# A change to a kernel

A Trainium2 kernel in raw Bass. Each change is traced through the code before it is run; then its result is given, and at the end why.

## The inputs

From the reference program:

~~~python
kernel_name = 'mk_macaron_d1_jaxref_r8_e3f896'
~~~

The reference program's inputs, by name, type and shape:

~~~text
L0_attn_x: float32 [1, 2048, 128]
L0_attn_wq: float32 [128, 128]
L0_attn_bq: float32 [128]
L0_attn_wk: float32 [128, 128]
L0_attn_bk: float32 [128]
L0_attn_wv: float32 [128, 128]
L0_attn_bv: float32 [128]
L0_attn_wo: float32 [128, 128]
L0_attn_bo: float32 [128]
L0_ffn_W_fc: float32 [512, 128]
L0_ffn_ln_w: float32 [512]
L0_ffn_ln_b: float32 [512]
L0_ffn_W_proj: float32 [128, 512]
~~~

## The kernel

This version passes the check below.

~~~python
from contextlib import ExitStack
import numpy as np
import concourse.bass as bass
from concourse import mybir
F32 = mybir.dt.float32
BF16 = mybir.dt.bfloat16
ALU = mybir.AluOpType
ACT = mybir.ActivationFunctionType
AX = mybir.AxisListType
P = 128
S = 2048
D = 128
H = 512
NH = 16
HD = D // NH
NT = S // P
CT = 4
NC = NT // CT
CS = CT * P
KH = H // P
LN_EPS = 1e-5
ABS_EPS = 1e-6
Q_PART = (0, 1, 0, 1, 2, 0)
K_PART = (0, 1, 1, 0, 0, 2)
HR = 64
R_QK = len(Q_PART) * HD
R_ALL = R_QK + 3
PAIRS = NH // 2
SCALE = float(1.0 / np.sqrt(np.float32(HD)))
TURNS = 2 * PAIRS // 2
VW = 2 * HD
VCOLS = NH * VW + 32 - VW
A_STEP = CT * NC
B_STEP = 2 * NT
QH = CS // 2
PV_LAG = 2
LEAD = 25
PRING = 16
NG = NC * PAIRS
UNITS = NG * A_STEP
CUT_AT = 2
REC_AT = 6
OUT_AT = 2
ROW_DMAS = 4
OD_DMAS = 4
LATE = {(NG - 2, 23): ("O", 0), (NG - 2, 27): ("O", 1), (NG - 2, 31): ("O", 2),
        (NG - 1, 7): ("F", 0), (NG - 1, 15): ("F", 1), (NG - 1, 23): ("F", 2)}
QSTEPS = 12
K_CUT = (9, 12)
WARM = 10
SETUP_V = 9
W_DMAS = 11
C_TILE = CT
C_TWO = 2
C_EXP = 3
C_ONE = 1
C_RING = PRING // 2
def rope_tables():
    inv = (1.0 / 10000.0 ** (np.arange(0, HD, 2, dtype=np.float32) / np.float32(HD))).astype(np.float32)
    ang = (np.arange(S, dtype=np.float32)[:, None] * inv[None, :]).astype(np.float32).astype(np.float64)
    cos = np.concatenate([np.cos(ang), np.cos(ang)], 1)
    sin = np.concatenate([-np.sin(ang), np.sin(ang)], 1)
    both = np.stack([cos, sin], 0).astype(np.float32)
    return np.ascontiguousarray(both.reshape(2, NT, P, HD).transpose(2, 0, 1, 3))
def macaron(nc, x, wq, bq, wk, bk, wv, bv, wo, bo, w_fc, ln_w, ln_b, w_proj, out):
    rope_dram = nc.inline_tensor(rope_tables(), name="rope_tables").ap()
    with ExitStack() as ctx:
        def sb(name, shape, dt=F32):
            return ctx.enter_context(nc.sbuf_tensor(name, shape, dt))
        def sem(name):
            return ctx.enter_context(nc.semaphore(name))
        ps = ctx.enter_context(nc.psum_tensor("ps", [P, 8, 512], F32))
        psb = ps[:, :, :].bitcast(BF16)
        FC, TP = 0, 7
        PR = (6, 4)
        TR = (4, 5, 6)
        A0, EXP, PO = 0, (4, 5, 7), 6
        X = sb("X", [P, NT, D])
        X1 = sb("X1", [P, NT, D])
        X2 = sb("X2", [P, NT, D])
        Y = X1
        XB = sb("XB", [P, NT, D])
        ring = sb("ring", [P, PRING, CS])
        hid = ring[:, 0:KH, :]
        sq = ring[:, KH:2 * KH, :]
        sqsum = ring[:, 2 * KH:3 * KH - 1, :]
        XT = ring[:, 3 * KH - 1, :]
        xn = sb("xn", [P, CT, D])
        st = sb("st", [P, NT, 6])
        mv = sb("mv", [P, NT, 2])
        ve = sb("ve", [P, NT])
        rs = sb("rs", [P, NT])
        mean2 = sb("mean2", [P, CT])
        msq4 = sb("msq4", [P, CT])
        var4 = sb("var4", [P, CT])
        rsh = sb("rsh", [P, CT])
        eps = sb("eps", [P, CT])
        half_neg = sb("half_neg", [P, CT])
        ident = sb("ident", [P, P])
        identb = sb("identb", [P, P], BF16)
        ones = sb("ones", [P, P])
        wfc_n = sb("wfc_n", [P, KH, D])
        wpj_n = sb("wpj_n", [P, H])
        tern = sb("tern", [P, 2, H], BF16)
        below = sb("below", [P, 2, H], BF16)
        asum = sb("asum", [P, 2])
        gam = sb("gam", [P, 2])
        thr = sb("thr", [P, 2])
        nthr = sb("nthr", [P, 2])
        WfcT = sb("WfcT", [P, H])
        WpT = sb("WpT", [P, KH, D])
        WpS = sb("WpS", [P, KH, D])
        wbar = sb("wbar", [P, D])
        WpC = sb("WpC", [P, KH, D + 1])
        lnw = sb("lnw", [P, KH])
        lnb = sb("lnb", [P, KH])
        lnbB = sb("lnbB", [P, KH, P])
        halfb = sb("halfb", [P, D])
        w_n = sb("w_n", [P, 4, D])
        WT = sb("WT", [P, 4, D])
        biasB = sb("biasB", [P, 4, D])
        rope = sb("rope", [P, 2, NT, HD])
        qk = ring[:, 4:6, :].rearrange("p n (t d) -> p n t d", t=CT)
        qc = X[:, 0:2 * CT, :].rearrange("p (n t) d -> p n t d", n=2)
        qs = X[:, 2 * CT:4 * CT, :].rearrange("p (n t) d -> p n t d", n=2)
        terms = sb("terms", [P, 2, CT, NH, HR], BF16)
        KT = sb("KT", [P, PAIRS, S], BF16)
        QT = sb("QT", [P, PAIRS, S], BF16)
        XF = QT[:, 0:2, :].rearrange("p j n -> p (j n)").bitcast(F32)
        OT = X[:, :, :].rearrange("p t d -> p (t d)")
        late_rows = terms[:, :, :, :, :].rearrange("p n t h r -> p (n t h r)").bitcast(F32)
        OD = late_rows[:, 0:4 * CS].rearrange("p (c s n) -> p c s n", c=2, s=2)
        xl = late_rows[:, 4 * CS:8 * CS].rearrange("p (c t d) -> p c t d", c=NC, t=CT)
        Vx = sb("Vx", [P, NT, VCOLS])
        mh = sb("mh", [P, 2, 2, CT, NC])
        top = sb("top", [P, 2 * CT])
        cuts = sb("cuts", [P, 2, 2 * CT])
        zeros = sb("zeros", [P, 2 * CT])
        warm_in = sb("warm_in", [P, H], BF16)
        table = sb("table", [P, 2])
        mp = sb("mp", [P, 2, 32], BF16)
        mrow = sb("mrow", [P, 2, 32], BF16)
        outT = sb("outT", [P, 2, QH])
        wo_n = sb("wo_n", [P, D])
        x_in = sem("x_in")
        w_in = sem("w_in")
        wf_in = sem("wf_in")
        ident0 = sem("ident0")
        consts = sem("consts")
        setup_v = sem("setup_v")
        setup_p = sem("setup_p")
        ln_mv = sem("ln_mv")
        ln_ve = sem("ln_ve")
        ln_rs = sem("ln_rs")
        xn_ready = sem("xn_ready")
        xt_done = sem("xt_done")
        xt_ready = sem("xt_ready")
        fc_ready = sem("fc_ready")
        h_ready = sem("h_ready")
        sq_ready = sem("sq_ready")
        hid_used = sem("hid_used")
        h_var = sem("h_var")
        h_rs = sem("h_rs")
        pr_ready = sem("pr_ready")
        x1_ready = sem("x1_ready")
        xb_ready = sem("xb_ready")
        qkv_ready = sem("qkv_ready")
        qk_ev = sem("qk_ev")
        q_step = sem("q_step")
        sin_ready = sem("sin_ready")
        terms_k = sem("terms_k")
        terms_q = sem("terms_q")
        t_done = sem("t_done")
        t_ev = sem("t_ev")
        v_set = sem("v_set")
        m_in = [[sem(f"m_in{h}_{j}") for j in range(PAIRS)] for h in range(2)]
        a_ready = sem("a_ready")
        a_free = sem("a_free")
        b_ready = sem("b_ready")
        p_ready = sem("p_ready")
        pv_done = sem("pv_done")
        po_free = sem("po_free")
        m_step = sem("m_step")
        top_ready = sem("top_ready")
        mp_ready = sem("mp_ready")
        rows_ready = sem("rows_ready")
        o_out = [[sem(f"o_out{h}_{x}") for x in range(2)] for h in range(2)]
        od_rec = sem("od_rec")
        ot_ready = sem("ot_ready")
        turned = sem("turned")
        taken = sem("taken")
        o_ready = sem("o_ready")
        y_ready = sem("y_ready")
        y_out = sem("y_out")
        block = ctx.enter_context(nc.Block())
        def row_slots(h, j, c, a):
            to = QT[HR * h + R_QK:HR * h + R_ALL, j, c * CS:(c + 1) * CS]
            return to.rearrange("r (q a n) -> r q a n", q=CT, a=4)[:, :, a, :]
        def sum_rows(h, kind, half, g):
            j, c = g % PAIRS, g // PAIRS
            r, to = 64 * h + 32 * half + HD * kind, 64 * h + HD * j
            return (OD[to:to + HD, c % 2, kind, half * QH:(half + 1) * QH], outT[r:r + HD, g % 2, :])
        def late_tiles(bank):
            return ps[:, bank, :].rearrange("p (t d) -> p t d", t=CT)
        def o_tiles(c):
            return late_tiles(A0 + c if c < NC - 1 else FC)
        def f_tiles(c):
            return late_tiles((A0 + 3, A0, A0 + 1, FC + 1)[c])
        def chunk(t, c):
            return t[:, bass.ds(c * CT, CT), :]
        @block.sync
        def _(sp):
            sp.dma_start(wfc_n[:, :, :], w_fc.rearrange("(k p) d -> p k d", p=P)).then_inc(wf_in, 16)
            sp.dma_start(wpj_n[:, :], w_proj).then_inc(wf_in, 16)
            sp.dma_start(X[:, :, :], x.rearrange("a (t p) d -> p (a t) d", p=P)).then_inc(x_in, 16)
            def rows(g):
                j, c = g % PAIRS, g // PAIRS
                sp.wait_ge(rows_ready, g + 1)
                for a in range(4):
                    sp.dma_start(row_slots(0, j, c, a), mrow[32 * a:32 * a + 3 * CT, g % 2, :])\
                        .then_inc(m_in[0][j], 16)
            def sums(g):
                sp.wait_ge(po_free, g + C_ONE + 1)
                if g >= 2 * PAIRS and g % PAIRS == 0:
                    sp.wait_ge(ot_ready, g // PAIRS - 1)
                for kind in range(2):
                    for half in range(2):
                        to, at = sum_rows(0, kind, half, g)
                        sp.dma_start(to, at).then_inc(o_out[0][g % 2], 16)
            rows(0)
            for g in range(NG):
                if g:
                    sums(g - 1)
                if g + 1 < NG:
                    rows(g + 1)
            sums(NG - 1)
            for c in range(NC):
                sp.wait_ge(y_ready, c + 1)
                sp.dma_start(out.rearrange("a (t p) d -> p (a t) d", p=P)[:, c * CT:(c + 1) * CT, :],
                             chunk(Y, c)).then_inc(y_out, 16)
            sp.wait_ge(y_out, 16 * NC)
        @block.gpsimd
        def _(pool):
            g = nc.gpsimd
            for free, credit in ((xt_done, C_ONE), (xt_ready, C_ONE), (h_ready, C_TILE), (pr_ready, C_ONE),
                                 (sq_ready, C_ONE), (hid_used, C_ONE),
                                 (x1_ready, C_TWO), (qk_ev, C_TILE), (terms_k, C_ONE), (terms_q, C_ONE),
                                 (t_done, TURNS), (t_ev, C_EXP), (p_ready, C_EXP), (pv_done, C_RING),
                                 (po_free, C_ONE)):
                pool.sem_inc(free, credit)
            g.memset(ident[:, :], 0.0)
            g.memset(identb[:, :], 0.0)
            g.memset(mp[:, :, :], 0.0).then_inc(ident0, 1)
            pool.wait_ge(ident0, 1)
            g.affine_select(out=ident[:, :], in_=ident[:, :], compare_op=ALU.not_equal, fill=1.0, base=0,
                            pattern=[[-1, P]], channel_multiplier=1)
            g.affine_select(out=identb[:, :], in_=identb[:, :], compare_op=ALU.not_equal, fill=1.0, base=0,
                            pattern=[[-1, P]], channel_multiplier=1)
            g.memset(half_neg[:, :], -0.5)
            g.memset(zeros[:, :], 0.0)
            g.memset(warm_in[:, :], 1.0)
            g.memset(eps[:, :], LN_EPS)
            g.memset(WpC[:, :, D:D + 1], 1.0)
            g.memset(ones[:, :], 1.0).then_inc(consts, 1)
            pool.wait_ge(consts, 1)
            def ln_scale(which, c, b):
                n = c + NC * which + 1
                pool.wait_ge(ln_mv, n)
                t = slice(b * CT, (b + 1) * CT)
                g.tensor_tensor(ve[:, t], mv[:, t, 1], eps[:, :], ALU.add).then_inc(ln_ve, 1)
                pool.wait_ge(ln_ve, n)
                g.tensor_tensor(rs[:, t], ve[:, t], half_neg[:, :], ALU.pow).then_inc(ln_rs, 1)
            def residual(p, c):
                g.tensor_tensor(chunk(XB, c), chunk((X, X2)[p], c),
                                halfb[:, :].unsqueeze(1).broadcast_to([P, CT, D]), ALU.add).then_inc(xb_ready, 1)
            def hidden_scale(p, c):
                pool.wait_ge(h_var, c + p * NC + 1)
                g.tensor_tensor(rsh[:, :], var4[:, :], half_neg[:, :], ALU.pow).then_inc(h_rs, 1)
            for c in range(NC):
                ln_scale(0, c, c)
            g.memset(Vx[:, :, :], 0.0).then_inc(v_set, 1)
            pool.wait_ge(v_set, 1)
            g.memset(Vx[:, :, 0:NH * VW].rearrange("p t (h n) -> p t h n", n=VW)[:, :, :, HD:VW], 1.0)
            g.memset(terms[:, 0, :, :, R_QK:HR], 0.0)
            g.memset(terms[:, 1, :, :, R_QK:HR], 1.0).then_inc(v_set, 1)
            pool.wait_ge(setup_v, SETUP_V)
            with pool.Fori(0, NC - 1) as c:
                residual(0, c)
                hidden_scale(0, c)
            ln_scale(1, 0, 0)
            residual(0, NC - 1)
            hidden_scale(0, NC - 1)
            pool.wait_ge(w_in, 16 * W_DMAS)
            def project_chunk(c, more):
                if more:
                    ln_scale(1, c + 1, 0)
                pool.wait_ge(qk_ev, c * CT + 2 * CT)
                for n in range(2):
                    x4 = qk[:, n, :, :].rearrange("p t (h d) -> p t h d", d=HD)
                    s4 = qs[:, n, :, :].rearrange("p t (h d) -> p t h d", d=HD)
                    sin = rope[:, 1, bass.ds(c * CT, CT), :].unsqueeze(2)
                    half = HD // 2
                    g.tensor_tensor(s4[:, :, :, 0:half], x4[:, :, :, half:HD],
                                    sin[:, :, :, 0:half].broadcast_to([P, CT, NH, half]), ALU.mult)
                    g.tensor_tensor(s4[:, :, :, half:HD], x4[:, :, :, 0:half],
                                    sin[:, :, :, half:HD].broadcast_to([P, CT, NH, half]), ALU.mult)\
                        .then_inc(sin_ready, 1)
                g.tensor_tensor(chunk(X2, c), chunk(X1, c),
                                biasB[:, 3, :].unsqueeze(1).broadcast_to([P, CT, D]), ALU.add).then_inc(xb_ready, 1)
            with pool.Fori(0, NC - 1) as c:
                project_chunk(c, True)
            project_chunk(NC - 1, False)
            MSTEPS = 4
            def cut_max(i):
                done = [0]
                def step(ins):
                    done[0] += 1
                    ins.then_inc(m_step, 1)
                    pool.wait_ge(m_step, i * MSTEPS + done[0])
                def by_head(t):
                    return t.rearrange("p (h q) -> p h q", h=2)
                parts = mp[:, i % 2, 0:2 * 3 * CT].rearrange("p (h r q) -> p h r q", h=2, r=3)
                whole, zero = by_head(top[:, :]), by_head(zeros[:, :])
                left, rest = by_head(cuts[:, 0, :]), by_head(cuts[:, 1, :])
                pool.wait_ge(top_ready, i + 1)
                if i >= 2:
                    pool.wait_ge(rows_ready, i - 1)
                step(g.tensor_tensor(parts[:, :, 0, :], zero, whole, ALU.subtract))
                step(g.tensor_tensor(left, whole, parts[:, :, 0, :], ALU.add))
                step(g.tensor_tensor(parts[:, :, 1, :], zero, left, ALU.subtract))
                step(g.tensor_tensor(rest, left, parts[:, :, 1, :], ALU.add))
                g.tensor_tensor(parts[:, :, 2, :], zero, rest, ALU.subtract).then_inc(mp_ready, 1)
                assert done[0] == MSTEPS
            def rows(i):
                j, c = i % PAIRS, i // PAIRS
                pool.wait_ge(rows_ready, i + 1)
                for a in range(4):
                    g.dma_start(row_slots(1, j, c, a), mrow[32 * a + 3 * CT:32 * a + 6 * CT, i % 2, :])\
                        .then_inc(m_in[1][j], 16)
            def sums(i):
                pool.wait_ge(po_free, i + C_ONE + 1)
                if i >= 2 * PAIRS and i % PAIRS == 0:
                    pool.wait_ge(ot_ready, i // PAIRS - 1)
                for kind in range(2):
                    for half in range(2):
                        to, at = sum_rows(1, kind, half, i)
                        g.dma_start(to, at).then_inc(o_out[1][i % 2], 16)
            def divide(c):
                pool.wait_ge(od_rec, c + 1)
                g.tensor_tensor(OT[:, c * CS:(c + 1) * CS], OD[:, c % 2, 0, :], OD[:, c % 2, 1, :], ALU.mult)\
                    .then_inc(ot_ready, 1)
            pool.wait_ge(t_ev, C_EXP + TURNS * NC)
            cut_max(0)
            rows(0)
            for i in range(NG):
                if i:
                    sums(i - 1)
                if i + 1 < NG:
                    cut_max(i + 1)
                    rows(i + 1)
                if i > PAIRS and i % PAIRS == 2:
                    divide(i // PAIRS - 1)
            for c in range(NC - 1):
                ln_scale(2, c, c)
                residual(1, c)
            sums(NG - 1)
            hidden_scale(1, 0)
            ln_scale(2, NC - 1, NC - 1)
            residual(1, NC - 1)
            hidden_scale(1, 1)
            hidden_scale(1, 2)
            hidden_scale(1, 3)
        @block.vector
        def _(dve):
            v = nc.vector
            def rows_of(src, c, i):
                return src[:, bass.ds(c * CT + i, 1), :].rearrange("p t d -> p (t d)")
            def row_stats(src, c, b):
                for i in range(CT):
                    v.bn_stats(st[:, b * CT + i, :], rows_of(src, c, i))
                dve.drain()
                for i in range(CT):
                    last = v.bn_aggr(mv[:, b * CT + i, :], st[:, b * CT + i, :])
                last.then_inc(ln_mv, 1)
            def norm_rows(which, src, c, b):
                dve.wait_ge(ln_rs, c + NC * which + 1)
                if which < 2:
                    dve.wait_ge(xt_done, c + NC * which + C_ONE)
                for i in range(CT):
                    last = v.tensor_scalar(xl[:, c, i, :] if which == 2 else xn[:, i, :], rows_of(src, c, i), mv[:, b * CT + i, 0:1],
                                           rs[:, b * CT + i:b * CT + i + 1], ALU.subtract, ALU.mult)
                last.then_inc(xn_ready, 1)
            chain = [0]
            def link(ins):
                chain[0] += 1
                ins.then_inc(setup_v, 1)
                dve.wait_ge(setup_v, chain[0])
            dve.wait_ge(wf_in, 32)
            natural = (wfc_n[:, :, :].rearrange("p k d -> p (k d)"), wpj_n[:, :])
            v.tensor_reduce(asum[:, 0:1], natural[0], AX.X, ALU.add, apply_absolute_value=True)
            link(v.tensor_reduce(asum[:, 1:2], natural[1], AX.X, ALU.add, apply_absolute_value=True))
            dve.wait_ge(setup_p, 1)
            link(v.tensor_scalar(gam[:, :], ps[:, TP, 0:2], 1.0 / (H * D), ABS_EPS, ALU.mult, ALU.add))
            v.tensor_scalar(thr[:, :], gam[:, :], 0.5, None, ALU.mult)
            link(v.tensor_scalar(nthr[:, :], gam[:, :], -0.5, None, ALU.mult))
            for n in range(2):
                last = v.tensor_scalar(below[:, n, :], natural[n], nthr[:, n:n + 1], None, ALU.is_lt)
            link(last)
            for n in range(2):
                last = v.scalar_tensor_tensor(tern[:, n, :], natural[n], thr[:, n:n + 1], below[:, n, :],
                                              ALU.is_gt, ALU.subtract)
            link(last)
            dve.wait_ge(x_in, 16)
            row_stats(X, 0, 0)
            dve.wait_ge(setup_p, 2)
            v.tensor_copy(WfcT[:, :], psb[:, TR[0], 0:H])
            link(v.tensor_copy(WpT[:, :, :], psb[:, TR[1], 0:H].rearrange("p (k d) -> p k d", k=KH)))
            row_stats(X, 1, 1)
            norm_rows(0, X, 0, 0)
            dve.wait_ge(w_in, 16 * W_DMAS)
            dve.wait_ge(consts, 1)
            for k in range(KH):
                v.tensor_scalar(WpS[:, k, :], WpT[:, k, :], lnw[:, k:k + 1], None, ALU.mult)
                v.tensor_scalar(lnbB[:, k, :], ones[:, :], lnb[:, k:k + 1], None, ALU.mult)
            link(v.tensor_copy(wo_n[:, :].rearrange("p (h j d) -> p h j d", h=2, j=PAIRS),
                               w_n[:, 3, :].rearrange("p (j h d) -> p h j d", j=PAIRS, h=2)))
            norm_rows(0, X, 1, 1)
            row_stats(X, 2, 2)
            row_stats(X, 3, 3)
            norm_rows(0, X, 2, 2)
            dve.wait_ge(setup_p, 3)
            v.tensor_copy(WT[:, :, :], ps[:, TR[0], :].rearrange("p (n d) -> p n d", n=4))
            v.tensor_scalar(halfb[:, :], ps[:, TR[1], 0:D], 0.5, None, ALU.mult)
            link(v.tensor_scalar(wbar[:, :], ps[:, TR[1], D:2 * D], 1.0 / H, None, ALU.mult))
            link(v.tensor_tensor(WpC[:, :, 0:D], WpS[:, :, :], wbar[:, :].unsqueeze(1).broadcast_to([P, KH, D]),
                                 ALU.subtract))
            assert chain[0] == SETUP_V, chain[0]
            norm_rows(0, X, 3, 3)
            def square(p, c, k):
                dve.wait_ge(h_ready, (c + p * NC) * KH + k + C_TILE + 1)
                v.tensor_tensor(sq[:, k, :], hid[:, k, :], hid[:, k, :], ALU.mult)
            def add_square(k):
                dve.drain()
                return v.tensor_tensor(sqsum[:, k - 1, :], sqsum[:, k - 2, :] if k > 1 else sq[:, 0, :],
                                       sq[:, k, :], ALU.add)
            def results(c):
                return ps[:, PR[c]:PR[c] + 2, 0:2 * (D + 2)].rearrange("p b (t n) -> p b t n", t=2)
            def by_bank(t):
                return t.rearrange("p (b t) -> p b t", b=2)
            def variance(p, c, parity):
                o = results(parity)
                dve.wait_ge(pr_ready, c + p * NC + C_ONE + 1)
                v.tensor_scalar(by_bank(mean2[:, :]), o[:, :, :, D], 2.0 / H, None, ALU.mult)
                v.tensor_scalar(by_bank(var4[:, :]), o[:, :, :, D + 1], 4.0 / H, 4.0 * LN_EPS, ALU.mult, ALU.add)
                dve.drain()
                v.tensor_tensor(msq4[:, :], mean2[:, :], mean2[:, :], ALU.mult)
                dve.drain()
                v.tensor_tensor(var4[:, :], var4[:, :], msq4[:, :], ALU.subtract)
                dve.drain()
                v.tensor_scalar(var4[:, :], var4[:, :], 4.0 * LN_EPS, None, ALU.max).then_inc(h_var, 1)
            def update(p, c, parity):
                o = results(parity)
                dst = (X1, Y)[p]
                dve.wait_ge(xb_ready, c + 2 * p * NC + 1)
                dve.wait_ge(h_rs, c + p * NC + 1)
                for i in range(CT):
                    last = v.scalar_tensor_tensor(rows_of(dst, c, i), o[:, i // 2, i % 2, 0:D],
                                                  rsh[:, i:i + 1], rows_of(XB, c, i), ALU.mult, ALU.add)
                last.then_inc((x1_ready, y_ready)[p], 1)
            def squares(p, c):
                for k in range(KH):
                    square(p, c, k)
                    if k:
                        last = add_square(k)
                last.then_inc(sq_ready, 1)
            def chunk_and_next(p, c, parity):
                square(p, c + 1, 0)
                variance(p, c, parity)
                square(p, c + 1, 1)
                add_square(1)
                square(p, c + 1, 2)
                add_square(2)
                update(p, c, parity)
                square(p, c + 1, 3)
                add_square(3).then_inc(sq_ready, 1)
            squares(0, 0)
            with dve.Fori(0, NC // 2 - 1) as d:
                chunk_and_next(0, 2 * d, 0)
                chunk_and_next(0, 2 * d + 1, 1)
            dve.wait_ge(x1_ready, C_TWO + 1)
            row_stats(X1, 0, 0)
            chunk_and_next(0, NC - 2, 0)
            norm_rows(1, X1, 0, 0)
            variance(0, NC - 1, 1)
            update(0, NC - 1, 1)
            dve.wait_ge(v_set, 2)
            dve.wait_ge(x1_ready, NC + C_TWO)
            def by_head(t, n):
                return t[:, n, :, :].rearrange("p t (h d) -> p (t h) d", d=HD)
            def term(n, r):
                return terms[:, n, :, :, :].rearrange("p t h r -> p (t h) r")[:, :, r * HD:(r + 1) * HD]
            def project_chunk(c, more):
                if more:
                    row_stats(X1, c + 1, 0)
                for i in range(CT):
                    dve.wait_ge(qkv_ready, c * CT + i + 1)
                    v.tensor_tensor(qk[:, :, i, :], ps[:, FC + i, 0:2 * D].rearrange("p (n d) -> p n d", n=2),
                                    biasB[:, 0:2, :], ALU.add)
                    last = v.tensor_tensor(
                        Vx[:, bass.ds(c * CT + i, 1), 0:NH * VW].rearrange("p t (h n) -> p (t h) n", n=VW)[:, :, 0:HD],
                        ps[:, FC + i, 2 * D:3 * D].rearrange("p (h n) -> p h n", n=HD),
                        biasB[:, 2, :].rearrange("p (h n) -> p h n", n=HD), ALU.add)
                    last.then_inc(qk_ev, 1)
                if more:
                    norm_rows(1, X1, c + 1, 0)
                done = [0]
                def step(ins):
                    done[0] += 1
                    ins.then_inc(q_step, 1)
                    return done[0]
                def after(n):
                    dve.wait_ge(q_step, c * QSTEPS + n)
                def cosine(n):
                    return step(v.tensor_tensor(qc[:, n, :, :].rearrange("p t (h d) -> p t h d", d=HD),
                                                qk[:, n, :, :].rearrange("p t (h d) -> p t h d", d=HD),
                                                rope[:, 0, bass.ds(c * CT, CT), :].unsqueeze(2)
                                                .broadcast_to([P, CT, NH, HD]), ALU.mult))
                def rotated(n, cos):
                    after(cos)
                    dve.wait_ge(sin_ready, 2 * c + n + 1)
                    return step(v.tensor_tensor(by_head(qk, n), by_head(qc, n), by_head(qs, n), ALU.add))
                def cut(n, r, whole, ready):
                    after(ready)
                    return step(v.tensor_copy(term(n, r), by_head(whole, n)))
                def rest(n, r, whole, ready):
                    after(ready)
                    return step(v.tensor_tensor(by_head(qc, n), by_head(whole, n), term(n, r), ALU.subtract))
                def last_part(n, r, ready):
                    after(ready)
                    return step(v.tensor_tensor(term(n, r), by_head(qc, n), term(n, 1), ALU.subtract))
                dve.wait_ge(qk_ev, c * CT + 2 * CT)
                cos_q = cosine(0)
                cos_k = cosine(1)
                q = rotated(0, cos_q)
                dve.wait_ge(t_done, c * TURNS + PAIRS // 2)
                q0 = cut(0, 0, qk, q)
                k = rotated(1, cos_k)
                left = rest(0, 0, qk, q0)
                v.tensor_copy(term(0, 2), term(0, 0))
                q1 = cut(0, 1, qc, left)
                v.tensor_copy(term(0, 5), term(0, 0))
                last_part(0, 4, q1)
                v.tensor_copy(term(0, 3), term(0, 1)).then_inc(terms_q, 1)
                dve.wait_ge(t_done, c * TURNS + TURNS)
                k0 = cut(1, 0, qk, k)
                left = rest(1, 0, qk, k0)
                k1 = cut(1, 1, qc, left)
                k2 = last_part(1, 5, k1)
                assert (k0, k2, done[0]) == (*K_CUT, QSTEPS)
            with dve.Fori(0, NC - 1) as c:
                project_chunk(c, True)
            project_chunk(NC - 1, False)
            def row_max(n):
                u = n % A_STEP
                q, kb = u % CT, u // CT
                bank = A0 + 2 * (n % 2)
                dve.wait_ge(a_ready, n + 1)
                v.tensor_reduce(mh[:, n // A_STEP % 2, :, q, kb], ps[:, bank:bank + 2, :], AX.X, ALU.max)\
                    .then_inc(a_free, 1)
            def whole_max(i):
                dve.wait_ge(a_free, (i + 1) * A_STEP)
                if i:
                    dve.wait_ge(mp_ready, i)
                v.tensor_reduce(top[:, :], mh[:, i % 2, :, :, :].rearrange("p h q n -> p (h q) n"), AX.X, ALU.max)\
                    .then_inc(top_ready, 1)
            def max_rows(i):
                dve.wait_ge(mp_ready, i + 1)
                if i >= 2:
                    for h in range(2):
                        dve.wait_ge(m_in[h][(i - 2) % PAIRS], 16 * ROW_DMAS * ((i - 2) // PAIRS + 1))
                v.transpose(mrow[:, i % 2, :], mp[:, i % 2, :]).then_inc(rows_ready, 1)
            def reciprocals(c):
                for h in range(2):
                    for x in range(2):
                        dve.wait_ge(o_out[h][x], 16 * OD_DMAS * (c + 1) * PAIRS // 2)
                v.reciprocal(OD[:, c % 2, 1, :], OD[:, c % 2, 1, :]).then_inc(od_rec, 1)
            for n in range(UNITS):
                row_max(n)
                g, u = n // A_STEP, n % A_STEP
                if u == A_STEP - 1:
                    whole_max(g)
                if g and u == CUT_AT - 1:
                    max_rows(g - 1)
                if g > PAIRS and g % PAIRS == 3 and u == REC_AT:
                    reciprocals(g // PAIRS - 1)
            max_rows(NG - 1)
            def take(c):
                dve.wait_ge(turned, c + 1)
                v.tensor_copy(XF[:, c * CS:(c + 1) * CS].rearrange("p (t d) -> p t d", t=CT), f_tiles(c)).then_inc(taken, 1)
            def output_chunk(c):
                dve.wait_ge(o_ready, c + 1)
                v.tensor_tensor(chunk(X2, c), o_tiles(c), chunk(X2, c), ALU.add).then_inc(x1_ready, 1)
                dve.wait_ge(x1_ready, c + NC + C_TWO + 1)
                row_stats(X2, c, c)
            dve.wait_ge(xb_ready, 2 * NC)
            for c in range(NC - 1):
                output_chunk(c)
            dve.wait_ge(b_ready, (NG - 4) * B_STEP)
            for c in range(NC - 1):
                norm_rows(2, X2, c, c)
                if c:
                    take(c - 1)
            take(NC - 2)
            squares(1, 0)
            reciprocals(NC - 1)
            dve.wait_ge(od_rec, NC)
            v.tensor_tensor(OT[:, (NC - 1) * CS:NC * CS], OD[:, (NC - 1) % 2, 0, :], OD[:, (NC - 1) % 2, 1, :],
                            ALU.mult).then_inc(ot_ready, 1)
            square(1, 1, 0)
            variance(1, 0, 0)
            square(1, 1, 1)
            add_square(1)
            output_chunk(NC - 1)
            square(1, 1, 2)
            add_square(2)
            update(1, 0, 0)
            square(1, 1, 3)
            add_square(3).then_inc(sq_ready, 1)
            norm_rows(2, X2, NC - 1, NC - 1)
            square(1, 2, 0)
            variance(1, 1, 1)
            take(NC - 1)
            square(1, 2, 1)
            add_square(1)
            update(1, 1, 1)
            square(1, 2, 2)
            add_square(2)
            square(1, 2, 3)
            add_square(3).then_inc(sq_ready, 1)
            square(1, 3, 0)
            variance(1, 2, 0)
            square(1, 3, 1)
            add_square(1)
            update(1, 2, 0)
            square(1, 3, 2)
            add_square(2)
            square(1, 3, 3)
            add_square(3).then_inc(sq_ready, 1)
            variance(1, NC - 1, 1)
            update(1, NC - 1, 1)
        @block.scalar
        def _(act):
            a = nc.scalar
            act.dma_start(lnw[:, :], ln_w.rearrange("(k p) -> p k", p=P), allow_slow_non_contiguous=True)\
                .then_inc(w_in, 16)
            act.dma_start(lnb[:, :], ln_b.rearrange("(k p) -> p k", p=P), allow_slow_non_contiguous=True)\
                .then_inc(w_in, 16)
            for n, w in enumerate((wq, wk, wv, wo)):
                act.dma_start(w_n[:, n, :], w).then_inc(w_in, 16)
            for n, b in enumerate((bq, bk, bv, bo)):
                act.dma_start(biasB[:, n, :], b.partition_broadcast(P)).then_inc(w_in, 16)
            act.dma_start(rope[:, :, :, :], rope_dram).then_inc(w_in, 16)
            def take_xt(slot, c, to):
                act.wait_ge(xt_done, c + NC * slot + C_ONE + 1)
                a.copy(to, ps[:, TP, :]).then_inc(xt_ready, 1)
            def gelu(p, c, k):
                act.wait_ge(fc_ready, (c + p * NC) * KH + k + 1)
                a.activation(hid[:, k, :], ps[:, FC + k, :], ACT.Gelu).then_inc(h_ready, 1)
            def take_xf(c):
                take_xt(0, c, XF[:, c * CS:(c + 1) * CS])
            def ffn(p):
                if p == 0:
                    take_xf(0)
                for k in range(KH):
                    gelu(p, 0, k)
                if p == 0:
                    for c in range(1, NC):
                        take_xf(c)
                with act.Fori(1, NC) as c:
                    act.wait_ge(hid_used, c + p * NC + C_ONE)
                    act.wait_ge(sq_ready, c + p * NC + C_ONE)
                    for k in range(KH):
                        gelu(p, c, k)
            act.wait_ge(consts, 1)
            a.activation(table[:, 0:1], half_neg[:, 0:1], ACT.Gelu)
            ffn(0)
            act.wait_ge(v_set, 2)
            def project_chunk(c, more):
                if more:
                    take_xt(1, c + 1, XT)
                tk = terms[:, 1, :, :, :].rearrange("p t h r -> p (t h) r")
                def copy_part(to, r):
                    return a.copy(tk[:, :, to * HD:(to + 1) * HD], tk[:, :, r * HD:(r + 1) * HD])
                act.wait_ge(q_step, c * QSTEPS + K_CUT[0])
                copy_part(3, 0)
                copy_part(4, 0)
                act.wait_ge(q_step, c * QSTEPS + K_CUT[1])
                copy_part(2, 1).then_inc(terms_k, 1)
                for m in range(TURNS):
                    to, e = (QT, KT)[m // 4], m % 4
                    act.wait_ge(t_done, c * TURNS + m + TURNS + 1)
                    a.copy(to[:, 2 * e:2 * e + 2, bass.ds(c * CS, CS)],
                           psb[:, TR[m % 3], :].rearrange("p (j n) -> p j n", j=2)).then_inc(t_ev, 1)
            take_xt(1, 0, XT)
            with act.Fori(0, NC - 1) as c:
                project_chunk(c, True)
            project_chunk(NC - 1, False)
            def exp_tile(g, k):
                n = g * B_STEP + k
                act.wait_ge(b_ready, n + 1)
                if k % 2 == 0:
                    act.wait_ge(pv_done, n // 2 + 1)
                a.activation(ring[:, n % PRING, :], ps[:, EXP[n % C_EXP], :], ACT.Exp, scale=SCALE).then_inc(p_ready, 1)
            def take_out(g):
                act.wait_ge(pv_done, (g + 1) * NT + C_RING)
                if g >= 2:
                    for h in range(2):
                        act.wait_ge(o_out[h][g % 2], 16 * OD_DMAS * (g // 2))
                a.copy(outT[:, g % 2, :], ps[:, PO, 0:QH]).then_inc(po_free, 1)
            for g in range(NG):
                for k in range(B_STEP):
                    exp_tile(g, k)
                    if g and k == OUT_AT:
                        take_out(g - 1)
            take_out(NG - 1)
            ffn(1)
        @block.tensor
        def _(pe):
            t = nc.tensor
            def put_xt(slot, c):
                pe.wait_ge(xn_ready, c + NC * slot + 1)
                pe.wait_ge(xt_ready, c + NC * slot + C_ONE)
                for i in range(CT):
                    last = t.transpose(ps[:, TP, i * P:(i + 1) * P], xn[:, i, :], ident[:, :])
                last.then_inc(xt_done, 1)
            def expand_block(p, c, k):
                pe.wait_ge(h_ready, (c + p * NC) * KH + k + 1)
                t.matmul(ps[:, FC + k, :], WfcT[:, k * P:(k + 1) * P], XF[:, bass.ds(c * CS, CS)],
                         start=True, stop=True).then_inc(fc_ready, 1)
            def expand(p, c):
                for k in range(KH):
                    expand_block(p, c, k)
            def warm(n, bank):
                for _ in range(n):
                    t.matmul(ps[:, bank, 0:H], identb[:, :], warm_in[:, :], start=True, stop=True)
            pe.wait_ge(consts, 1)
            pe.wait_ge(setup_v, 1)
            t.matmul(ps[:, TP, 0:2], ones[:, :], asum[:, :], start=True, stop=True).then_inc(setup_p, 1)
            pe.wait_ge(setup_v, 5)
            for n in range(2):
                for k in range(KH):
                    last = t.transpose(psb[:, TR[n], k * P:(k + 1) * P], tern[:, n, k * P:(k + 1) * P], identb[:, :])
            last.then_inc(setup_p, 1)
            warm(WARM, TR[2])
            def other_weights():
                pe.wait_ge(setup_v, 7)
                pe.wait_ge(w_in, 16 * W_DMAS)
                for n in range(4):
                    t.transpose(ps[:, TR[0], n * P:(n + 1) * P], w_n[:, n, :] if n < 3 else wo_n[:, :], ident[:, :])
                for k in range(KH):
                    t.matmul(ps[:, TR[1], 0:D], lnbB[:, k, :], WpT[:, k, :], start=(k == 0), stop=(k == KH - 1))
                for k in range(KH):
                    last = t.matmul(ps[:, TR[1], D:2 * D], ones[:, :], WpS[:, k, :], start=(k == 0),
                                    stop=(k == KH - 1))
                last.then_inc(setup_p, 1)
            put_xt(0, 0)
            pe.wait_ge(xt_ready, C_ONE + 1)
            expand(0, 0)
            put_xt(0, 1)
            other_weights()
            put_xt(0, 2)
            pe.wait_ge(xt_ready, C_ONE + 2)
            expand(0, 1)
            put_xt(0, 3)
            pe.wait_ge(xt_ready, NC + C_ONE)
            pe.wait_ge(setup_v, SETUP_V)
            def out_tile(i, parity):
                bank = PR[parity] + i // 2
                return ps[:, bank, i % 2 * (D + 2):(i % 2 + 1) * (D + 2)]
            def contract(p, c, parity):
                pe.wait_ge(h_ready, (c + p * NC + 1) * KH + C_TILE)
                if p == 0:
                    pe.wait_ge(x1_ready, c + C_TWO - 1)
                elif c >= 2:
                    pe.wait_ge(y_ready, c - 1)
                for i in range(CT):
                    for k in range(KH):
                        last = t.matmul(out_tile(i, parity)[:, 0:D + 1], hid[:, k, i * P:(i + 1) * P], WpC[:, k, :],
                                        start=(k == 0), stop=(k == KH - 1))
                last.then_inc(hid_used, 1)
            def sum_squares(p, c, parity):
                pe.wait_ge(sq_ready, c + p * NC + C_ONE + 1)
                for i in range(CT):
                    last = t.matmul(out_tile(i, parity)[:, D + 1:D + 2], sqsum[:, KH - 2, i * P:(i + 1) * P],
                                    ones[:, 0:1], start=True, stop=True)
                last.then_inc(pr_ready, 1)
            def both(p, c, parity):
                contract(p, c, parity)
                sum_squares(p, c, parity)
            with pe.Fori(0, NC // 2 - 1) as d:
                both(0, 2 * d, 0)
                expand(0, 2 * d + 2)
                both(0, 2 * d + 1, 1)
                expand(0, 2 * d + 3)
            both(0, NC - 2, 0)
            both(0, NC - 1, 1)
            pe.wait_ge(h_ready, NC * KH + C_TILE)
            def project(c):
                pe.wait_ge(xt_ready, c + NC + C_ONE + 1)
                for i in range(CT):
                    pe.wait_ge(qk_ev, c * CT + i + 1)
                    t.matmul(ps[:, FC + i, 0:3 * D], XT[:, i * P:(i + 1) * P],
                             WT[:, 0:3, :].rearrange("p n d -> p (n d)"), start=True, stop=True).then_inc(qkv_ready, 1)
            def turn_terms(c, m):
                n, e = m // 4, m % 4
                if e == 0:
                    pe.wait_ge((terms_q, terms_k)[n], c + C_ONE + 1)
                pe.wait_ge(t_ev, c * TURNS + (C_EXP if m < 3 else m + 1))
                for j in range(2):
                    for i in range(CT):
                        last = t.transpose(psb[:, TR[m % 3], (j * CT + i) * P:(j * CT + i + 1) * P],
                                           terms[:, n, i, 4 * e + 2 * j:4 * e + 2 * j + 2, :]
                                           .rearrange("p h r -> p (h r)"), identb[:, :])
                last.then_inc(t_done, 1)
            put_xt(1, 0)
            project(0)
            pe.wait_ge(x1_ready, NC + C_TWO)
            with pe.Fori(0, NC - 1) as c:
                put_xt(1, c + 1)
                project(c + 1)
                for m in range(TURNS):
                    turn_terms(c, m)
            def max_mm(m):
                n, x = m // 2, m % 2
                g, u = n // A_STEP, n % A_STEP
                j, c = g % PAIRS, g // PAIRS
                h, q, kb = 1 - x, u % CT, u // CT
                rows = slice(HR * h, HR * h + R_QK)
                if x == 0 and n >= 2:
                    pe.wait_ge(a_free, n - 1)
                at = c * CS + q * P
                mm = t.matmul(ps[:, A0 + 2 * (n % 2) + h, :], QT[rows, j, at:at + P],
                              KT[rows, j, kb * CS:(kb + 1) * CS], start=True, stop=True)
                if x:
                    mm.then_inc(a_ready, 1)
            def exp_mm(g, k):
                kt, h = k // 2, k % 2
                n, j, c = g * B_STEP + k, g % PAIRS, g // PAIRS
                rows = slice(HR * h, HR * h + R_ALL)
                if k == 0:
                    for x in range(2):
                        pe.wait_ge(m_in[x][j], (c + 1) * 16 * ROW_DMAS)
                if n >= C_EXP:
                    pe.wait_ge(p_ready, n + 1)
                t.matmul(ps[:, EXP[n % C_EXP], :], KT[rows, j, kt * P:(kt + 1) * P], QT[rows, j, c * CS:(c + 1) * CS],
                         start=True, stop=True).then_inc(b_ready, 1)
            def pv_tile(n):
                g, kt = n // NT, n % NT
                if kt == 0:
                    pe.wait_ge(po_free, g + C_ONE)
                pe.wait_ge(p_ready, 2 * (n + 1) + C_EXP)
                for h in range(2):
                    col = (2 * (g % PAIRS) + h) * VW
                    for half in range(2):
                        r = 64 * h + 32 * half
                        mm = t.matmul(ps[r:r + 32, PO, 0:QH], Vx[:, kt, col:col + 32],
                                      ring[:, (2 * n + h) % PRING, half * QH:(half + 1) * QH],
                                      start=(kt == 0), stop=(kt == NT - 1))
                mm.then_inc(pv_done, 1)
            def late(kind, c):
                if kind == "O":
                    pe.wait_ge(ot_ready, c + 1)
                    if c < NC - 1:
                        pe.wait_ge(a_free, UNITS)
                    else:
                        pe.wait_ge(h_ready, (c - 2 + NC) * KH + C_TILE + 1)
                    for i in range(CT):
                        at = c * CS + i * P
                        last = t.matmul(o_tiles(c)[:, i, :], OT[:, at:at + P], WT[:, 3, :], start=True, stop=True)
                    last.then_inc(o_ready, 1)
                else:
                    pe.wait_ge(xn_ready, c + 2 * NC + 1)
                    if c == NC - 1:
                        pe.wait_ge(h_ready, (c - 1 + NC) * KH + C_TILE + 2)
                    for i in range(CT):
                        last = t.transpose(f_tiles(c)[:, i, :], xl[:, c, i, :], ident[:, :])
                    last.then_inc(turned, 1)
            for m in range(TURNS):
                turn_terms(NC - 1, m)
                if m == 2:
                    pe.wait_ge(qk_ev, NT + C_TILE)
                    pe.wait_ge(t_ev, TURNS * NC // 2 + C_EXP)
                if m >= 2:
                    for x in range(2):
                        max_mm(2 * (m - 2) + x)
            for m in range(2 * (TURNS - 2), 2 * LEAD):
                if m == A_STEP:
                    pe.wait_ge(t_ev, TURNS * NC + C_EXP)
                max_mm(m)
                if m >= A_STEP and m % 2:
                    warm(1, EXP[1])
            pe.wait_ge(xt_ready, 2 * NC + C_ONE)
            for g in range(NG):
                for k in range(B_STEP):
                    n = g * B_STEP + k
                    exp_mm(g, k)
                    if n + 2 * LEAD < 2 * UNITS:
                        max_mm(n + 2 * LEAD)
                    if k % 2 and n // 2 >= PV_LAG:
                        pv_tile(n // 2 - PV_LAG)
                    if (g, k) in LATE:
                        late(*LATE[g, k])
            for n in range(NG * NT - PV_LAG, NG * NT):
                pv_tile(n)
            pe.wait_ge(taken, NC - 1)
            expand(1, 0)
            pe.wait_ge(p_ready, NG * B_STEP + C_EXP)
            pe.wait_ge(po_free, NG + C_ONE)
            expand(1, 1)
            both(1, 0, 0)
            late("O", NC - 1)
            for k in range(1, KH):
                expand_block(1, 2, k)
            pe.wait_ge(x1_ready, 2 * NC + C_TWO)
            expand_block(1, 2, 0)
            both(1, 1, 1)
            late("F", NC - 1)
            contract(1, 2, 0)
            pe.wait_ge(taken, NC)
            expand(1, 3)
            sum_squares(1, 2, 0)
            both(1, 3, 1)
_INS = ['L0_attn_x', 'L0_attn_wq', 'L0_attn_bq', 'L0_attn_wk', 'L0_attn_bk', 'L0_attn_wv', 'L0_attn_bv',
        'L0_attn_wo', 'L0_attn_bo', 'L0_ffn_W_fc', 'L0_ffn_ln_w', 'L0_ffn_ln_b', 'L0_ffn_W_proj']
_OUTS = [((1, S, D), 'float32')]
def kernel(**inputs):
    import numpy as _np
    import concourse.bacc as _bacc
    from concourse import mybir as _mybir
    from concourse.bass_utils import run_bass_kernel_spmd as _run
    nc = _bacc.Bacc("TRN2", target_bir_lowering=False, num_devices=1)
    arrays, args = {}, []
    for name in _INS:
        a = _np.ascontiguousarray(inputs[name])
        arrays[f"in_{name}_dram"] = a
        args.append(nc.dram_tensor(f"in_{name}_dram", a.shape, _mybir.dt.from_np(a.dtype), kind="ExternalInput").ap())
    for i, (shape, dtype) in enumerate(_OUTS):
        dt = _mybir.dt.from_np(_np.dtype(dtype))
        args.append(nc.dram_tensor(f"out_{i}_dram", shape, dt, kind="ExternalOutput").ap())
    macaron(nc, *args)
    r = _run(nc, [arrays], core_ids=[0])
    return r.results[0]["out_0_dram"]
~~~

## The check

Each version is built for the chip and then run in the instruction-level simulator with its race detector on. The run must end, and the outputs must be finite and agree with the reference within bounds. A version can fail by a data race, a semaphore race, a deadlock, NaN or inf, wrong values, a read of memory that it has not written, or a refusal by the build. The simulator fills memory that was never written with NaN and refuses most reads of bytes that still belong to an earlier tile. The race detector takes semaphore waits and drains, with what follows from them, as order. Queue order serves between TensorE's matmuls and transposes, except in the row-tile case below; on another engine it does not order a compute instruction's write after an earlier compute instruction's read, whatever the distance. It also counts as data races, when nothing orders them, two engines on one PSUM bank and 32-partition quadrant, reads included; two matmuls from different row tiles of one tiling mode into one bank and quadrant; and two Pool instructions in which different Q7 cores both read or both write the same 16 partitions, the cores being counted from each operand's start partition. A wait on an engine's compute instruction covers its earlier compute instructions. Most reads of SBUF or PSUM bytes last written under another tensor's name are refused, padding included.

## Change 1, to the kernel above

~~~diff
--- before.py
+++ after.py
@@ -43,6 +43,9 @@
 OUT_AT = 2
 ROW_DMAS = 4
 OD_DMAS = 4
+WIDE_FROM = (2 * (UNITS - LEAD) + 3) // 4 * 4
+WIDE = 5
+WIDE_OUT_AT = 6
 LATE = {(NG - 2, 23): ("O", 0), (NG - 2, 27): ("O", 1), (NG - 2, 31): ("O", 2),
         (NG - 1, 7): ("F", 0), (NG - 1, 15): ("F", 1), (NG - 1, 23): ("F", 2)}
 QSTEPS = 12
@@ -203,9 +206,14 @@
         def late_tiles(bank):
             return ps[:, bank, :].rearrange("p (t d) -> p t d", t=CT)
         def o_tiles(c):
-            return late_tiles(A0 + c if c < NC - 1 else FC)
+            return late_tiles(A0 + c % 2 if c < NC - 1 else FC)
         def f_tiles(c):
-            return late_tiles((A0 + 3, A0, A0 + 1, FC + 1)[c])
+            return late_tiles((A0 + 1, A0, A0 + 1, FC + 1)[c])
+        def exp_bank(n):
+            if n < WIDE_FROM:
+                return EXP[n % C_EXP]
+            i = (n - WIDE_FROM) % WIDE
+            return EXP[(WIDE_FROM + i) % C_EXP] if i < C_EXP else A0 + i - 1
         def chunk(t, c):
             return t[:, bass.ds(c * CT, CT), :]
         @block.sync
@@ -710,7 +718,7 @@
                 act.wait_ge(b_ready, n + 1)
                 if k % 2 == 0:
                     act.wait_ge(pv_done, n // 2 + 1)
-                a.activation(ring[:, n % PRING, :], ps[:, EXP[n % C_EXP], :], ACT.Exp, scale=SCALE).then_inc(p_ready, 1)
+                a.activation(ring[:, n % PRING, :], ps[:, exp_bank(n), :], ACT.Exp, scale=SCALE).then_inc(p_ready, 1)
             def take_out(g):
                 act.wait_ge(pv_done, (g + 1) * NT + C_RING)
                 if g >= 2:
@@ -720,7 +728,7 @@
             for g in range(NG):
                 for k in range(B_STEP):
                     exp_tile(g, k)
-                    if g and k == OUT_AT:
+                    if g and k == (OUT_AT if g * B_STEP < WIDE_FROM else WIDE_OUT_AT):
                         take_out(g - 1)
             take_out(NG - 1)
             ffn(1)
@@ -850,9 +858,13 @@
                 if k == 0:
                     for x in range(2):
                         pe.wait_ge(m_in[x][j], (c + 1) * 16 * ROW_DMAS)
-                if n >= C_EXP:
+                if n >= WIDE_FROM + WIDE:
+                    pe.wait_ge(p_ready, n - WIDE + 1 + C_EXP)
+                elif n >= WIDE_FROM + C_EXP:
+                    pe.wait_ge(a_free, UNITS)
+                elif n >= C_EXP:
                     pe.wait_ge(p_ready, n + 1)
-                t.matmul(ps[:, EXP[n % C_EXP], :], KT[rows, j, kt * P:(kt + 1) * P], QT[rows, j, c * CS:(c + 1) * CS],
+                t.matmul(ps[:, exp_bank(n), :], KT[rows, j, kt * P:(kt + 1) * P], QT[rows, j, c * CS:(c + 1) * CS],
                          start=True, stop=True).then_inc(b_ready, 1)
             def pv_tile(n):
                 g, kt = n // NT, n % NT
@@ -872,6 +884,8 @@
                     pe.wait_ge(ot_ready, c + 1)
                     if c < NC - 1:
                         pe.wait_ge(a_free, UNITS)
+                        if c >= 2:
+                            pe.wait_ge(x1_ready, NC + C_TWO + c - 1)
                     else:
                         pe.wait_ge(h_ready, (c - 2 + NC) * KH + C_TILE + 1)
                     for i in range(CT):
@@ -906,15 +920,22 @@
                     exp_mm(g, k)
                     if n + 2 * LEAD < 2 * UNITS:
                         max_mm(n + 2 * LEAD)
-                    if k % 2 and n // 2 >= PV_LAG:
-                        pv_tile(n // 2 - PV_LAG)
+                    if n < WIDE_FROM:
+                        if k % 2 and n // 2 >= PV_LAG:
+                            pv_tile(n // 2 - PV_LAG)
+                    elif k % 4 == 1 and n > WIDE_FROM + 1:
+                        pv_tile(n // 2 - PV_LAG - 2)
+                        pv_tile(n // 2 - PV_LAG - 1)
                     if (g, k) in LATE:
                         late(*LATE[g, k])
-            for n in range(NG * NT - PV_LAG, NG * NT):
+            pe.wait_ge(taken, NC - 1)
+            expand_block(1, 0, 0)
+            expand_block(1, 0, 1)
+            for n in range(NG * NT - PV_LAG - 2, NG * NT):
                 pv_tile(n)
-            pe.wait_ge(taken, NC - 1)
-            expand(1, 0)
             pe.wait_ge(p_ready, NG * B_STEP + C_EXP)
+            expand_block(1, 0, 2)
+            expand_block(1, 0, 3)
             pe.wait_ge(po_free, NG + C_ONE)
             expand(1, 1)
             both(1, 0, 0)
~~~

### Trace

1. The diff, hunk by hunk.
 - Constants: `WIDE_FROM`, `WIDE = 5`, `WIDE_OUT_AT = 6`.
 - `o_tiles`: chunks 0, 1, 2 now sit in PSUM banks 0, 1, 0 (were 0, 1, 2). `f_tiles`: chunks 0, 1, 2 in banks 1, 0, 1 (chunk 0 was in bank 3). New `exp_bank(n)`.
 - Scalar: the exp read uses `exp_bank(n)`; `take_out` moves to k = 6 in late groups.
 - `exp_mm`: new waits on `p_ready` and `a_free`; output to `exp_bank(n)`.
 - `late("O", 2)`: added wait on `x1_ready`.
 - PE main loop: PV tiles in pairs from `WIDE_FROM`; the `taken` wait and `expand_block(1,0,0..1)` go before the tail PV tiles; blocks 2 and 3 go after the `p_ready` wait.

2. Numbers. UNITS = 512, LEAD = 25, B_STEP = 32, so `WIDE_FROM` = 977 // 4 * 4 = 976, which is group 30, k = 16. The last `max_mm` (m = 1023) is issued at n = 973, so no max matmul is issued in the wide region. 976 % 3 = 1, hence i = 0..4 gives banks 5, 7, 4, 2, 3. For i < 3 this equals the old `EXP[n % 3]`.

3. Does each wide exp matmul wait for its bank?
 - n = 976..978 take `pe.wait_ge(p_ready, n + 1)`. The credit is 3, so tile n-3 has been read, and n-3 used the same bank.
 - n = 979, 980 (banks 2, 3) wait `a_free` >= 512. No credit goes to `a_free` and one comes per `row_max`, so all 512 reads of banks 0 to 3 are finished.
 - n = 981 waits `p_ready` >= 981-5+1+3 = 980 = 3 + 977, so tile 976 has been read; it is the previous tenant of bank 5. n = 1023 waits 1022, which is tile 1018.
 The period is five, so tile n-5 is always the previous tenant.

4. Row tiles: n and n-5 differ in h, so the same bank is written from the row tile at 0 and then from that at 64. The Trainium skill's PSUM page makes software keep different row tiles in one bank apart. The chain from exp matmul through `b_ready`, activation and `p_ready` to the next matmul orders them. For n = 979 in bank 2, the older h = 0 max writes are ordered through `a_ready` and `a_free`.

5. Can the `a_free` wait at n = 979 deadlock? `row_max(511)` needs `a_ready` 512, issued at n = 973. In group 31 vector passes `max_rows(30)`, which needs `mp_ready` 31 from `cut_max(30)`, run by pool at i = 29 after `sums(28)`, that is after `take_out(28)` at (29, 2). All this lies before n = 979. No cycle.

6. PV sequence: n = 975 issues PV 485. The first wide pair is at n = 981 (977 fails `n > WIDE_FROM + 1`): 490-4 = 486 and 487. Next n = 985: 488, 489. Last n = 1021: 506, 507. The tail is `range(508, 512)`. No gap and no repeat, so start and stop flags fall at kt = 0 and 15 as before.

7. Does delayed PV starve the 16-slot ring? `exp_tile(n)` for even n needs PV tile n/2-8 done. Tile 976 needs PV 480, issued at n = 965. Tile 1022 needs PV 503, issued at n = 1017. Tile 1018, which matmul 1023 awaits, needs PV 501, issued at 1013. A pair at odd n needs exp tiles up to n-6. Both directions close.

8. `take_out(30)`: 31 * 32 = 992 >= 976, so it runs at k = 6, n = 998. It waits `pv_done` 31 * 16 + 8, meaning PV 0..495. PV 494 and 495 are issued at n = 997. PV 496 is issued at n = 1001 and waits `po_free` 32, which this `take_out` gives. Group 30 keeps k = 2 since 960 < 976; its PV 479 is issued at n = 963, whose exp matmul waits only for tile 960.

9. The late F0 at (31, 7), n = 999, waits `xn_ready` 9. That needs `ln_rs` 9 from pool, behind `sums(30)` with `po_free` 32, hence `take_out(30)` after exp tile 998. Matmul 998 and PV 495 were issued earlier on PE, so scalar can reach it. Pool's `ln_scale(2, 2)` also needs `output_chunk(2)`, fed by O2 at n = 991. This closes.

10. Bank 0: O0 at n = 983, then O2 at n = 991. The new wait is `x1_ready` >= NC + C_TWO + 1 = 7. Credit 2 and four first-layer updates make 6; the seventh is the `tensor_tensor` of `output_chunk(0)`, which itself reads bank 0. Can vector get there? It first runs `max_rows(31)`, needing `cut_max(31)` at pool i = 30 after `sums(29)`, thus `take_out(29)` at n = 962; and `xb_ready` 8, met by four residuals plus four projections. No dependence on anything past n = 991.

11. Banks for F. F0 (bank 1, held by O1) waits `xn_ready` 9, raised after all three `output_chunk` calls on vector. F1 (bank 0, held by O2) waits 10, likewise later than `output_chunk(2)`. F2 (bank 1, held by F0) waits 11: vector's loop is norm 0; norm 1, `take(0)`; norm 2, `take(1)`. So 11 comes after `take(0)` read bank 1. Does norm 2 need F2? No, `take(0)` needs only `turned` 1. F1's write to bank 0 may overlap `take(0)` on bank 1, different banks. Exp uses 2, 3, 4, 5, 7 and PV 6, so there is no collision.

12. Tail: `taken` >= 3 means `take(0..2)` are done, so banks 0 and 1 are read out and XF chunk 0 is written. `take(2)` needs F2 at n = 1015 and nothing from PV 508..511; `sums(31)` on pool comes after the norm scales. `expand_block(1,0,0)` needs `h_ready` 17; the first layer left 16 + 4 = 20, which also satisfies blocks 2 and 3 (19 and 20). No deadlock.

13. Blocks 2 and 3 write banks 2 and 3, which exp now uses. `pe.wait_ge(p_ready, NG * B_STEP + C_EXP)` = 1027 stands before them, so every exp read is finished. `fc_ready` still rises in k order.

14. Does gelu overwrite ring slots PV still reads? `ffn(1)` follows `take_out(31)`, which waits for `pv_done` 520, all 512 PV tiles. The early blocks write only PSUM. `expand(1, 1)` still has `po_free` 33 and per-block `h_ready` 21 onwards. `late("O", 3)` and `late("F", 3)` keep banks 0 and 1 and their waits.

15. XF shares QT pairs 0 and 1. Their last readers are groups 24 and 25; vector's wait on `b_ready` 896 covers them, and wide groups 30 and 31 read pairs 6 and 7. Semaphores: every new wait names a semaphore raised in order by one engine, plus the pool credit long since posted (PE already waited `x1_ready` 6).

16. Nothing found fails. The riskiest new access is F2 into bank 1 while F0 may be unread, closed by `xn_ready` 11 following `take(0)` on vector; next is the reuse of banks 2 and 3 by exp, closed by `a_free` 512 before and `p_ready` 1027 after. The forecast is a pass.

Verdict before the run: it passes the check (chance of passing: 94 in 100).

### Result

The version passed the check. It also gave the right result on a Trainium2 chip.

## Why change 1 passed

A near version failed with a data race:

~~~text
PsumBankConflict: PSUM bank conflict (core 0): PE WRITE(ps) and the earlier DVE READ(ps) both use PSUM bank 0, partitions 0-31, and nothing orders them: the earlier instruction is DVE instruction #856 and engine PE is only synchronized with DVE instructions through #853.
Prior Instruction I-2951 : DVE TensorTensor wait:S[o_ready]>=1 out=[dt.float32@X2_set:[[2048, 128], [1, 512]]] in=[dt.float32@ps_set:[[4096, 128], [1, 512]], dt.float32@X2_set:[[2048, 128], [1, 512]]] op=AluOpType.add  update:S[x1_ready]++1
[cut]
~~~

From that version to this one:

~~~diff
--- before.py
+++ after.py
@@ -885,4 +885,6 @@
                     if c < NC - 1:
                         pe.wait_ge(a_free, UNITS)
+                        if c >= 2:
+                            pe.wait_ge(x1_ready, NC + C_TWO + c - 1)
                     else:
                         pe.wait_ge(h_ready, (c - 2 + NC) * KH + C_TILE + 1)
@@ -922,7 +924,7 @@
                         if k % 2 and n // 2 >= PV_LAG:
                             pv_tile(n // 2 - PV_LAG)
-                    elif k % 4 == 1:
-                        for b in range(2 if n > WIDE_FROM + 1 else 1):
-                            pv_tile(n // 2 - PV_LAG - (2 if n > WIDE_FROM + 1 else 1) + b)
+                    elif k % 4 == 1 and n > WIDE_FROM + 1:
+                        pv_tile(n // 2 - PV_LAG - 2)
+                        pv_tile(n // 2 - PV_LAG - 1)
                     if (g, k) in LATE:
                         late(*LATE[g, k])
~~~

The change puts two output tiles in one bank: `late_tiles(A0 + c % 2 if c < NC - 1 else FC)` gives O0 and O2 both bank 0. PE issues O0 at n = 983 and O2 at n = 991, while the only reader of O0 is the vector add in `output_chunk(0)`.

`pe.wait_ge(a_free, UNITS)` does not cover that add. It covers vector work up to `row_max(511)`, after which come `whole_max(31)`, `max_rows(31)` and then the add. The message fits this count: PE is synchronized through #853 and the read is #856, an add with `S[o_ready]>=1` that updates `x1_ready`. The message does not name the PE write, but only O2 fits: F1, the next user of bank 0, waits `xn_ready` 10, which vector raises after the add, and the added wait stands before O2 alone. The second hunk mends another fault: the near version issued PV 485 at n = 975 and again at n = 977. PV writes bank 6, so the message is not about that.

The line that holds is `pe.wait_ge(x1_ready, NC + C_TWO + c - 1)`. At c = 2 it asks for 7: the credit of 2, four first-layer updates and the add itself. Before this change no other output tile used O2's bank 2, and `a_free` covered the max tiles there, so the wait was not needed.

The rule is in the check and the message: two engines on one bank and quadrant need an order. The Trainium skill's PSUM page calls the same overlap a hardware error. The near version on a chip: not run.

The trace in hindsight. Step 10 decided it: it found O2 reusing bank 0 and counted `x1_ready` to 7, the add of `output_chunk(0)`, which is the read in the near version's message.

Step 7 has two false numbers. "Tile 1022 needs PV 503, issued at n = 1017": the pair 502, 503 is issued at n = 1013, since 1013 // 2 - 4 = 502. "needs PV 501, issued at 1013": the pair 500, 501 is issued at n = 1009. Both are earlier than stated, so the ring check still closes. Step 2's "For i < 3 this equals the old `EXP[n % 3]`" holds for n = 976 to 978 but not for every later tile: at n = 981 the old bank was 4 and the new one is 5. Step 3 uses it only for those three tiles, so its waits stand.

Step 16 ranked F2 into bank 1 first; the near version's run broke in bank 0. The pass settles, for the simulator, the deadlock questions of steps 5, 8, 9 and 12.

To carry over. When a change makes two matmul outputs share a PSUM bank that each had alone, check that the later write waits, directly or through a chain, on the reader of the earlier tile or on a later compute instruction of that reading engine; a wait on older work of that engine does not cover it.
